# A change to a kernel

A Trainium2 kernel in raw Bass. Each change is traced through the code before it is run; then its result is given, and at the end why.

## The inputs

From the reference program:

~~~python
kernel_name = 'mk_adaln_d1_jaxref_r4_26d60f'
~~~

The reference program's inputs, by name, type and shape:

~~~text
L0_attn_X: float32 [2, 1024, 512]
L0_attn_W_in: float32 [512, 1536]
L0_attn_b_in: float32 [1536]
L0_attn_W_out: float32 [512, 512]
L0_attn_b_out: float32 [512]
L0_attn_gamma: float32 [512]
L0_attn_beta: float32 [512]
L0_ffn_gate_w: float32 [512, 8]
L0_ffn_w_gate: float32 [8, 512, 352]
L0_ffn_w_up: float32 [8, 512, 352]
L0_ffn_w_down: float32 [8, 352, 512]
L0_ffn_sw_gate: float32 [512, 704]
L0_ffn_sw_up: float32 [512, 704]
L0_ffn_sw_down: float32 [704, 512]
L0_c: float32 [2, 512]
L0_wmod: float32 [512, 3072]
~~~

## The kernel

This version passes the check below. Parts that the changes do not touch are left out, as marked.

~~~python
import numpy as np
import concourse.bass as bass
from concourse import mybir
from contextlib import ExitStack
F32, F32R, I32 = mybir.dt.float32, mybir.dt.float32r, mybir.dt.int32
ALU, ACT, AX = mybir.AluOpType, mybir.ActivationFunctionType, mybir.AxisListType
P = 128
B, S, D = 2, 1024, 512
T = B * S
NT = T // P
NB = NT // B
GT = 4
GN = GT * P
NG = T // GN
DC = D // P
Q4 = P // 4
ROT = D // 2
EPS = 1e-5
E, H, HS = 8, 352, 704
SM = [min(P, HS - P * m) for m in range(-(-HS // P))]
RM = [min(P, H - P * m) for m in range(-(-H // P))]
NS, NR = len(SM), len(RM)
CT = 5
CAP = (CT - 1) * P + P // 2
CR = [min(P, CAP - P * j) for j in range(CT)]
ROUNDS = -(-T // CAP)
MORE = 2 * T // (CAP + 1)
ENTRIES = E + MORE + (E + MORE) % 2
COLS = ENTRIES * CT
# ... lines 30 to 35 stand in the diff
BY_VECTOR = ("c1", "mod", "qbias", "a0", "a1")
SLOT_A = {1: ["s1"], 2: ["sin_b"], 3: ["q0"], 4: ["q2"]}
SLOT_B = {0: ["sin_a", "cos_a"], 1: ["c1"], 2: ["cos_b"], 3: ["q1"], 4: ["q3"], 5: ["mod"], 6: ["qbias"], 9: ["a0"]}
def build(nc, X, W_in, b_in, W_out, b_out, gamma, beta, gate_w, w_gate, w_up, w_down,
          sw_gate, sw_up, sw_down, c, wmod, cos_t, sin_t, out):
# ... lines 41 to 46 left out
    with ctx:
        ctx.enter_context(nc.allow_non_contiguous_dma(reason="vectors of a few hundred values"))
        def sem(name):
            return ctx.enter_context(nc.semaphore(name))
        def region(stack):
            return lambda name, shape, dt=F32: stack.enter_context(nc.sbuf_tensor(name, shape, dt))
        sb = region(ctx)
# ... lines 54 to 60 stand in the diff
            al("xt_head", [P, NG // 2, 2 * DC * GN])
            slots = al("slots", [P, 4, 4 * D])
# ... lines 63 to 69 stand in the diff
            ksb = al("ksb", [P, 2, D])
            tq = al("tq", [P, 2, D])
# ... lines 72 to 90 left out
        bc_s = sb("bc_s", [P, B, D])
        bc_c = sb("bc_c", [P, B, D])
# ... lines 93 to 96 left out
        bc_sb, bc_cb, bc_g = bc_s, bc_gb, bc_c
# ... lines 98 to 171 left out
        with ExitStack() as routing:
# ... lines 173 to 178 left out
            both = al("both", [P, NT, E])
# ... lines 180 to 188 left out
        ewst = sb("ewst", [P, 2, NR * D])
# ... lines 190 to 193 left out
        with ExitStack() as one_hot_phase:
            al = region(one_hot_phase)
            hot_row = al("hot_row", [P, HOTS, P], F32R)
            hot_col = al("hot_col", [P, HOTS, 3, COLS], F32R)
            iota_c = al("iota_c", [P, max(P, COLS)])
# ... lines 199 to 204 stand in the diff
        early = slots[:, 0:2, :].rearrange("p s (h n) -> p (s h) n", h=2)
        rawkv = [slots[:, 2 + i, :].rearrange("p (k n) -> p k n", k=DC) for i in range(2)]
        cos, sin = slots[:, 0, 0:S], slots[:, 0, S:2 * S]
        MOD_SLOT = (2, 3, 1, 0)
        bank = [ctx.enter_context(nc.psum_tensor(f"bank{i}", [P, GN], F32)) for i in range(8)]
        T_BANKS, K_BANKS, V_BANKS, W_BANK, MISC_BANK = (0, 1), (2, 4), (3, 5), 6, 7
# ... lines 211 to 216 stand in the diff
            return bank[(6, 7, 0)[t % 3] if t < NT - GT else (6, 7)[t % 2]]
        consts, marks = sem("consts"), sem("marks")
        c_in, small_in, brow_in = sem("c_in"), sem("small_in"), sem("brow_in")
        early_in = [sem(f"early_in{k}") for k in range(DC)]
# ... lines 221 to 227 stand in the diff
        mod_rows, mod_out = sem("mod_rows"), sem("mod_out")
        ga_in, sb_in, cb_in, gb_in = sem("ga_in"), sem("sb_in"), sem("cb_in"), sem("gb_in")
# ... lines 230 to 258 left out
        s_down_mm, s_row = sem("s_down_mm"), sem("s_row")
# ... lines 260 to 262 left out
        ew_hi, ew_lo = sem("ew_hi"), sem("ew_lo")
        gi_ready, si_ready, picked_in = sem("gi_ready"), sem("si_ready"), [sem(f"picked_in{i}") for i in range(2)]
# ... lines 265 to 277 stand in the diff
            j = t % GT
            return xt[:, t // GT, part, :, j * P:(j + 1) * P]
# ... lines 280 to 283 left out
        def _(sp):
            def load_shared_in(k):
                at, full = slice(k * P, (k + 1) * P), HS - SM[-1]
                sp.dma_start(sgraw[:, k, 0:HS], sw_gate[at, :]).then_inc(sg_in[k], 16)
                sp.dma_start(sgraw[:, k, UP_LAST:UP_COL], sw_up[at, full:HS]).then_inc(sg_in[k], 16)
                sp.dma_start(sgraw[:, k, UP_COL:], sw_up[at, 0:full]).then_inc(sg_in[k], 16)
            def load_shared_down():
                full = (NS - 1) * P
                sp.dma_start(sdraw[:, 0:NS - 1, :], sw_down[0:full, :].rearrange("(k p) n -> p k n", p=P))\
                    .then_inc(sd_in, 16)
                for at in (0, SM[-1]):
                    sp.dma_start(sdraw[at:at + SM[-1], NS - 1, :], sw_down[full:HS, :]).then_inc(sd_in, 16)
            def load_x(n):
                if n >= GT:
                    sp.wait_ge(x_read, n - GT + 1)
# ... lines 299 to 305 stand in the diff
                                 src[2 * h * P:2 * (h + 1) * P, :].rearrange("(k p) n -> p k n", k=2)).then_inc(arrives, 16)
            def spread_mod(v, dst, arrives):
                sp.dma_start(dst[:, :, :], mod_d[:, v * D:(v + 1) * D].partition_broadcast(P)).then_inc(arrives, 16)
            for k in range(DC):
                sp.dma_start(early[:, k, :], wmod[k * P:(k + 1) * P, 0:2 * D]).then_inc(early_in[k], 16)
# ... lines 311 to 348 left out
            for v, part in enumerate((1, 0, 0, 1)):
                sp.dma_start(mod_d[:, v * D:(v + 1) * D], mrow[Q4 * v:Q4 * v + B, part, :]).then_inc(mod_out, 16)
# ... lines 351 to 383 left out
            def store_s(t):
                sp.wait_ge(s_row, t + 1)
# ... lines 386 to 388 left out
            def load_expert(w, par, pieces=range(3)):
                e = w if isinstance(w, int) else nc.sync.value_load(ent[0:1, bass.ds(w, 1)], min_val=0, max_val=E - 1)
                before = None if isinstance(w, int) else [sp.snap(3 * w + q - 1) for q in range(3)]
                for q in pieces:
                    slot = (par + q) % 2
# ... lines 394 to 397 left out
                    if q < 2:
                        src = (w_gate, w_up)[q][bass.ds(e, 1), :, :].rearrange("e (k p) n -> p (e k) n", p=P)
                        dst = ewst[:, slot, 0:DC * H].rearrange("p (k n) -> p k n", k=DC)
                        sp.dma_start(dst, src).then_inc(ew_in[q], 16)
                    else:
                        full = H // P
                        dst = ewst[:, slot, 0:full * D].rearrange("p (k n) -> p k n", k=full)
                        src = w_down[bass.ds(e, 1), 0:full * P, :].rearrange("e (k p) n -> p (e k) n", p=P)
                        sp.dma_start(dst, src).then_inc(ew_in[q], 16)
# ... lines 407 to 428 left out
        def _(pool):
# ... lines 430 to 498 left out
            def gather(w, par):
                pool.tensor_copy(gi[:, par, :], gidx[:, bass.ds(w * CT, CT)]).then_inc(gi_ready, 1)
                pool.wait_ge(gi_ready, w + 1)
                if not isinstance(w, int):
                    pool.wait_ge(rt_mm, CT * (w - 1))
# ... lines 504 to 510 left out
            def scatter(u, par):
                pool.tensor_copy(si[:, par, :], tab[:, bass.ds(u * CT, CT)]).then_inc(si_ready, 1)
                pool.wait_ge(si_ready, u + 1)
                for j in range(CT):
                    pool.wait_ge(y_ready, CT * u + j + 1 + 1)
                    pool.nop(nofuse=True)
                    pool.indirect_dma_start(out=out, out_offset=bass.IndirectOffsetOnAxis(ap=si[0:CR[j], par, j:j + 1], axis=0),
                                            in_=y[0:CR[j], j, :], in_offset=None, compute_op=ALU.add).then_inc(y_out, 16)
                pool.wait_ge(y_out, 16 * CT * (u + 1))
# ... lines 520 to 539 left out
        def _(act):
            def shared_in_hi(k):
                act.wait_ge(sg_in[k], 48)
                nc.scalar.activation(sgu[:, 0, k, :], sgraw[:, k, :], ACT.Copy).then_inc(sg_hi, 1)
            def shared_down_hi(half):
                act.wait_ge(sd_in, 48)
                at = slice(half * NS // 2, (half + 1) * NS // 2)
                nc.scalar.activation(sd[:, 0, at, :], sdraw[:, at, :], ACT.Copy).then_inc(sd_hi, 1)
# ... lines 548 to 552 left out
            def bias_row_hi(i):
                act.wait_ge(bias_mm, i + 1)
                nc.scalar.activation((bk, bv)[i][:, :], bank[(W_BANK, MISC_BANK)[i]][:, :], ACT.Copy).then_inc(bias_hi, 1)
# ... lines 556 to 561 left out
            def tokens_hi(t):
# ... lines 563 to 565 left out
                nc.scalar.activation(tokens(t, 0), chunked(bank[T_BANKS[t % 2]][:, :]), ACT.Copy).then_inc(t_hi, 1)
            def k_row(t):
# ... lines 568 to 570 left out
                nc.scalar.activation(ksb[:, t % 2, :], bank[K_BANKS[t % 2]][:, :], ACT.Copy).then_inc(k_copied, 1)
# ... lines 572 to 582 left out
            def read_misc(name):
# ... lines 584 to 590 left out
                else:
                    half = slice(0, GT) if name[-1] == "a" else slice(GT, NB)
# ... lines 593 to 598 left out
            def a_rows(b):
                act.wait_ge(w_mm, NB * (b + 1))
                nc.scalar.activation(arow[:, b, :], bank[W_BANK][:, b * ROT:(b + 1) * ROT], ACT.Copy).then_inc(arow_ready, 1)
            def scaled_q(b, k):
# ... lines 603 to 608 left out
                nc.scalar.activation(swq[:, 0, k, :], wqT[:, k, :], ACT.Copy, scale=a_col[:, b, k:k + 1]).then_inc(swq_hi, 1)
            act.wait_ge(c_in, 16 * B)
            nc.scalar.activation(scT[:, :, :], cT[:, :, :], ACT.Silu)
            nc.scalar.activation(scw[:, :, :, :], cT[:, :, :].unsqueeze(3).to_broadcast([P, DC, B, Q4 // B]),
                                 ACT.Silu).then_inc(sc_ready, 1)
            act.wait_ge(first_mm, 1)
            nc.scalar.activation(mrow[:, 0, :], bank[MISC_BANK][:, :], ACT.Copy).then_inc(first_row, 1)
            act.wait_ge(spread_mm, 1)
            nc.scalar.activation(bc_s[:, 0, :], bank[K_BANKS[0]][:, :], ACT.Copy).then_inc(s0_ready, 1)
# ... lines 618 to 627 left out
            for t in range(NT):
# ... lines 629 to 643 left out
                if t in (7, 8):
                    act.wait_ge(wo_in, 32)
                    for k in (2 * (t - 7), 2 * (t - 7) + 1):
                        nc.scalar.activation(wo[:, 0, k, :], rawo[:, k, :], ACT.Copy).then_inc(wo_hi, 1)
# ... lines 648 to 656 left out
            def m_block_hi(b, i):
                act.wait_ge(m32_ready, DC * b + i + 1)
                nc.scalar.activation(mw[:, b, 0, i, :], m32[:, i, :], ACT.Copy).then_inc(m_hi, 1)
# ... lines 660 to 664 left out
            def tokens2_hi(t):
# ... lines 666 to 673 left out
                nc.scalar.activation(tokens(t, 0), src, ACT.Copy).then_inc(t2_hi, 1)
            def read_parts(g):
# ... lines 676 to 678 left out
                nc.scalar.activation(turned, bank[PART_BANK][:, 0:P], ACT.Copy).then_inc(parts_read, 1)
            def s_silu_of(g, m):
# ... lines 681 to 687 left out
                nc.scalar.activation(gbuf[n % 3][0:r, :], bank[gate_banks(g, m)[0]][0:r, :], ACT.Silu).then_inc(s_silu, 1)
            def s_hi_of(g, m):
# ... lines 690 to 694 left out
                nc.scalar.activation(gtS[0:r, m, 0, :], gbuf[n % 3][0:r, :], ACT.Copy).then_inc(s_hi, 1)
# ... lines 696 to 700 left out
            nc.scalar.activation(bh[:, :], junk[:, :], ACT.Copy).then_inc(bh_hi, 1)
# ... lines 702 to 720 left out
            def shared(g):
# ... lines 722 to 729 left out
                s_hi_of(g, NS - 1)
                if not g:
# ... lines 732 to 748 stand in the diff
                    act.wait_ge(rt_mm, CT * w + s + 1)
                    src = bank[RT_BANKS[(par + s) % 2]]
                    if s < DC:
                        nc.scalar.activation(ht[par][:, 0, s, 0:GN], src[:, :], ACT.Copy).then_inc(rt_hi, 1)
                    else:
                        nc.scalar.activation(ht[par][:, 0, :, GN:CAP], chunked(src[:, :])[:, :, 0:CR[-1]],
                                             ACT.Copy).then_inc(rt_hi, 1)
            def select_gb(u, par, j):
                if j == 0:
                    act.wait_ge(wc_ready, u + 1)
# ... lines 759 to 773 stand in the diff
                    act.wait_ge(down_mm, CT * u + 1)
                nc.scalar.activation(gtR[0:r, 0, m, half * HALF:(half + 1) * HALF], gbuf[c % 3][0:r, 0:HALF],
                                     ACT.Copy)\
                    .then_inc(r_hi, 1)
# ... lines 778 to 789 left out
            picked_hi(0, 0, range(CT))
# ... lines 791 to 795 left out
            nc.scalar.preload_act_table(ACT.Silu)
            def pair(first, last):
                for par in range(2):
# ... lines 799 to 806 stand in the diff
                        for j in GB_AT[c]:
# ... lines 808 to 810 left out
                    r_hi_of(u, par, 2 * NR - 1)
                    if ahead:
                        picked_hi(u + 1, 1 - par, ROWS_AT[2 * NR - 1])
# ... lines 814 to 819 left out
        def _(dve):
# ... lines 821 to 825 left out
            def shared_in_lo(k):
                dve.wait_ge(sg_hi, k + 1)
                dve.tensor_tensor(sgu[:, 1, k, :], sgraw[:, k, :], sgu[:, 0, k, :].bitcast(F32), ALU.subtract)\
                    .then_inc(sg_lo, 1)
            def shared_down_lo(half):
                dve.wait_ge(sd_hi, half + 1)
                at = slice(half * NS // 2, (half + 1) * NS // 2)
                dve.tensor_tensor(sd[:, 1, at, :], sdraw[:, at, :], sd[:, 0, at, :].bitcast(F32), ALU.subtract)\
# ... lines 834 to 861 left out
            def tokens_lo(t):
                dve.wait_ge(t_hi, t + 1)
                dve.tensor_tensor(tokens(t, 1), chunked(bank[T_BANKS[t % 2]][:, :]), tokens(t, 0).bitcast(F32),
                                  ALU.subtract).then_inc(t_lo, 1)
            def weights_lo(i, chunks=range(DC)):
                for k in chunks:
                    dve.wait_ge(w_hi, DC * i + k + 1)
                    dve.scalar_tensor_tensor(wkv[:, 1, i, k, :], rawkv[i][:, k, :], gb_col[:, 0, k:k + 1],
                                             wkv[:, 0, i, k, :].bitcast(F32), ALU.mult, ALU.subtract).then_inc(w_lo, 1)
            def bias_rows(i):
                dve.wait_ge(bias_hi, i + 1)
                dve.scalar_tensor_tensor((bk, bv)[i][:, :], (bk, bv)[i][:, :].bitcast(F32), nodd[:, :],
                                         bank[(W_BANK, MISC_BANK)[i]][:, :], ALU.mult, ALU.add).then_inc(bias_ready, 1)
# ... lines 875 to 895 left out
            def read_misc(name):
                src = bank[MISC_BANK]
                dve.wait_ge(misc_mm, MISC.index(name) + 1)
                if name == "c1":
                    dve.tensor_scalar_add(bc_c[:, 1, :], src[:, :], 1.0).then_inc(misc_read, 1)
                elif name == "qbias":
                    dve.wait_ge(bias_in, 32)
                    dve.tensor_tensor(q_col[:, 0, :], src[:, 0:DC], b_col[:, :], ALU.add).then_inc(misc_read, 1)
# ... lines 904 to 911 left out
                else:
                    value, gate = mrow[:, 0, :], mrow[:, 1, :]
# ... lines 914 to 924 left out
            def scaled_q_lo(b, k):
                dve.wait_ge(swq_hi, DC * b + k + 1)
                dve.scalar_tensor_tensor(swq[:, 1, k, :], wqT[:, k, :], a_col[:, b, k:k + 1],
                                         swq[:, 0, k, :].bitcast(F32), ALU.mult, ALU.subtract).then_inc(swq_lo, 1)
# ... lines 929 to 984 left out
            def y_bias(b):
                at = slice(0, P) if b == 0 else slice(Q4, 2 * Q4)
# ... lines 987 to 991 left out
            def y_bias_rows():
                dve.wait_ge(bh_hi, 1)
                dve.scalar_tensor_tensor(bh[:, :], bh[:, :].bitcast(F32), nodd[:, :], junk[:, :],
                                         ALU.mult, ALU.add).then_inc(bh_ready, 1)
            def residual_part(t):
                n, b = NT + t, t // NB
                dve.wait_ge(xh_ready, t + 1)
                dve.scalar_tensor_tensor(u[:, t % 2, :], bc_g[:, b, :], std1[:, t:t + 1], xring[:, n % GT, :],
                                         ALU.add, ALU.mult).then_inc(x_read, 1)
            def second_rows(t):
# ... lines 1002 to 1006 left out
                dve.scalar_tensor_tensor(rows[:, j, :], u[:, t % 2, :], mv1[:, t, 0:1], bank[Y_BANKS[t % 2]][:, :],
                                         ALU.add, ALU.add).then_inc(x2_ready, 1)
                dve.wait_ge(x2_ready, t + 1)
                statistics(rows[:, j, :], mv2[:, t, :], ve[:, 2, t:t + 1], ve3_ready)
            def ffn_rows(t):
# ... lines 1012 to 1018 left out
                dve.scalar_tensor_tensor(hx[:, j, :], hx[:, j, :], rs[:, 2, t:t + 1], bc_sb[:, b, :],
                                         ALU.mult, ALU.add).then_inc(h2_ready, 1)
            def tokens2_lo(t):
                dve.wait_ge(t2_hi, t + 1)
                dve.tensor_tensor(tokens(t, 1), chunked(bank[T2_BANKS[t % 2]][:, :]), tokens(t, 0).bitcast(F32),
                                  ALU.subtract).then_inc(t2_lo, 1)
            def s_mul_of(g, m):
# ... lines 1026 to 1028 left out
                up = bank[gate_banks(g, m)[0]][r:P, :] if r == P // 2 else bank[gate_banks(g, m)[1]][0:r, :]
                dve.tensor_tensor(gbuf[n % 3][0:r, :], gbuf[n % 3][0:r, :], up, ALU.mult)\
                    .then_inc(s_mul, 1)
            def s_lo_of(g, m):
# ... lines 1033 to 1035 left out
                to = gtS[:, m, 1, :] if r == P else gtS[r:P, m, 0, :]
# ... lines 1037 to 1048 left out
            for b in range(B):
                last = dve.tensor_tensor(bc_g[:, b, :], bc_c[:, b, :], bc_ga[:, b, :], ALU.mult)
# ... lines 1051 to 1078 left out
            def one_hots(first, n):
                for i in range(first, min(first + n, PAIRS)):
                    k, t, at = i // NT, i % NT, i % HOTS
                    if i >= HOTS:
                        dve.wait_ge(hot_mm, i - HOTS + 1)
                    col = sl[:, k, t, :]
# ... lines 1085 to 1108 left out
            def shared_rows(g, tiles=range(GT)):
                b = g // (NG // B)
                for j in tiles:
# ... lines 1112 to 1115 left out
                    dve.tensor_tensor(xrow[:, t % 2, :], xrow[:, t % 2, :], srow[:, t % 2, :], ALU.add).then_inc(s_row, 1)
# ... lines 1117 to 1131 left out
            def second_score():
                top(1)
                dve.tensor_tensor(both[:, :, :], oh[:, 0, :, :], oh[:, 1, :, :], ALU.add).then_inc(both_ready, 1)
# ... lines 1135 to 1140 left out
            def slot_counts():
# ... lines 1142 to 1147 left out
                step, at = 1, 1
                while step < NT:
# ... lines 1150 to 1152 left out
                    at, step = 3 - at, 2 * step
                assert at == 1
            def slot_entries():
# ... lines 1156 to 1160 left out
                while step < E:
                    to = 2 if was == 1 else 1
# ... lines 1163 to 1177 left out
                dve.tensor_scalar(loops[:, 1:2], cntf[:, 1:2], 2.0, E - 2.0, ALU.mult, ALU.add).then_inc(loops_ready, 1)
            def slots():
# ... lines 1180 to 1192 left out
                for r in range(2, ROUNDS):
                    link(dve.scalar_tensor_tensor(flat(rd), flat(rr), float(CAP * r), flat(rd), ALU.is_ge, ALU.add))
                link(dve.scalar_tensor_tensor(flat(rr), flat(rd), -float(CAP), flat(rr), ALU.mult, ALU.add))
                link(dve.tensor_single_scalar(flat(qq), flat(rr), float(P), ALU.is_ge))
                for r in range(2, CT):
                    link(dve.scalar_tensor_tensor(flat(qq), flat(rr), float(P * r), flat(qq), ALU.is_ge, ALU.add))
                link(dve.scalar_tensor_tensor(flat(rr), flat(qq), -float(P), flat(rr), ALU.mult, ALU.add))
                link(dve.tensor_scalar(flat(sl), flat(ix), float(CT), float(E * CT), ALU.mult, ALU.add))
                link(dve.tensor_tensor(flat(rd), flat(rd), flat(ahead), ALU.add))
                link(dve.scalar_tensor_tensor(flat(sl), flat(rd), float(CT), flat(sl), ALU.mult, ALU.add))
                link(dve.tensor_tensor(flat(sl), flat(sl), flat(qq), ALU.add))
                link(dve.tensor_copy(flat(wt_hi), flat(wt)))
                dve.tensor_tensor(flat(wt_lo), flat(wt), flat(wt_hi).bitcast(F32), ALU.subtract).then_inc(slots_ready, 1)
                dve.wait_ge(slots_ready, 1)
            def columns():
# ... lines 1208 to 1212 left out
                link(dve.tensor_tensor(wf, wf, src[:, 2, :], ALU.add))
                link(dve.scalar_tensor_tensor(w01[:, 0, :], idf[:, :], 0.0, tab[:, :], ALU.is_equal, ALU.mult))
                link(dve.tensor_tensor(idf[:, :], idf[:, :], w01[:, 0, :], ALU.add))
                link(dve.tensor_scalar_add(idf[:, :], idf[:, :], -1.0))
                dve.tensor_copy(tab[:, :], idf[:, :])
                dve.tensor_scalar_min(gidx[:, :], idf[:, :], float(T - 1))
                link(dve.scalar_tensor_tensor(w01[:, 0, :], idf[:, :], float(S), wf, ALU.is_lt, ALU.mult))
# ... lines 1220 to 1235 stand in the diff
                    dve.wait_ge(rt_hi, CT * w + s + 1)
                    src = bank[RT_BANKS[(par + s) % 2]][:, :]
                    at = (slice(s, s + 1), slice(0, GN)) if s < DC else (slice(0, DC), slice(GN, CAP))
                    src = src.rearrange("p (k t) -> p k t", k=1) if s < DC else chunked(src)[:, :, 0:CR[-1]]
                    dve.tensor_tensor(ht[par][:, 1, at[0], at[1]], src, ht[par][:, 0, at[0], at[1]].bitcast(F32),
                                      ALU.subtract).then_inc(rt_lo, 1)
            def turn_columns(w, par):
                dve.tensor_copy(wc[:, par, :, :], w01[:, :, bass.ds(w * CT, CT)]).then_inc(wc_ready, 1)
            def select_gb(u, par, j):
# ... lines 1245 to 1258 stand in the diff
                    .then_inc(r_lo, 1)
            def expert_rows(u, j, par):
                dve.wait_ge(down_mm, CT * u + j + 1 + 1)
                dve.wait_ge(gsel_ready, CT * u + j + 1)
# ... lines 1263 to 1265 left out
                dve.tensor_tensor(y[0:r, j, :], bank[DOWN_BANKS[(par + j) % 2]][0:r, :], gsel[0:r, j, :], ALU.mult)\
                    .then_inc(y_ready, 1)
# ... lines 1268 to 1293 left out
            for s in range(CT):
# ... lines 1295 to 1304 left out
            def pair(first, last):
                for par in range(2):
# ... lines 1307 to 1313 stand in the diff
                            expert_lo(u + 1, 1 - par, EW_AT[c])
# ... lines 1315 to 1318 left out
                    r_lo_of(u, 2 * NR - 1)
                    if ahead:
                        picked_lo(u + 1, 1 - par, ROWS_AT[2 * NR - 1])
# ... lines 1322 to 1325 left out
                    for j in range(CT):
# ... lines 1327 to 1331 left out
        def _(pe):
            def product3(dst, a, b, first, last):
                nc.tensor.matmul(dst, a[0], b[0], start=first, stop=False)
                nc.tensor.matmul(dst, a[0], b[1], start=False, stop=False)
                return nc.tensor.matmul(dst, a[1], b[0], start=False, stop=last)
# ... lines 1337 to 1346 left out
            def spread_row(to, b, i):
                at = b * Q4 // B
                return nc.tensor.matmul(bank[to][:, :], rowsel[:, at:at + 1].to_broadcast([P, P]), mrow[:, i, :],
                                        start=True, stop=True)
            def bias_row(i):
                to = bank[(W_BANK, MISC_BANK)[i]]
# ... lines 1353 to 1367 left out
            def kv_matmul(t, i):
                to = bank[(K_BANKS, V_BANKS)[i][t % 2]][:, :]
# ... lines 1370 to 1373 left out
                for k in range(DC):
                    if t == 0:
                        pe.wait_ge(w_lo, DC * i + k + 1)
                    product3(to, [tokens(t, s)[:, k, :] for s in range(2)], [wkv[:, s, i, k, :] for s in range(2)],
# ... lines 1378 to 1380 left out
                nc.tensor.matmul(to, pairs4[:, :].to_broadcast([P, P]), (bk, bv)[i][:, :], start=False, stop=True)\
                    .then_inc((k_mm, v_mm)[i], 1)
            def misc(name):
                n = MISC.index(name)
                to = bank[W_BANK if name == "cos_a" else MISC_BANK]
# ... lines 1386 to 1391 left out
                elif name[0:3] in ("sin", "cos"):
                    src = cos if name[0] == "s" else sin
                    pe.wait_ge(sincos if name[0] == "s" else sinsq, 1)
                    for j in range(GT):
                        at = (j + (GT if name[-1] == "b" else 0)) * P
                        last = nc.tensor.transpose(to[:, j * P:(j + 1) * P], src[:, at:at + P], ident[:, :])
                elif name == "qbias":
                    for m in range(DC):
                        for k in range(DC):
                            last = nc.tensor.matmul(to[:, m:m + 1], q_columns(k, m), gb_col[:, 1, k:k + 1],
                                                    start=k == 0, stop=k == DC - 1)
                elif name[0] == "q":
                    pe.wait_ge(wq_in, 32)
# ... lines 1405 to 1412 stand in the diff
                                                    slots[:, MOD_SLOT[k], v * D:(v + 1) * D],
                                                    start=k == 0, stop=k == DC - 1)
                else:
# ... lines 1416 to 1418 left out
                    for two in range(2):
                        nc.tensor.matmul(to[:, 0:2], arow[:, b, two:ROT:2], asel[:, 2 * two:2 * two + 2],
                                         start=two == 0, stop=two == 1)
                    for half in range(2):
                        last = nc.tensor.matmul(to[:, 2 + half:3 + half], arow[:, b, half * P:(half + 1) * P],
# ... lines 1424 to 1427 left out
            def weighted_sums(t):
                b, at = t // NB, t % 2
# ... lines 1430 to 1433 left out
                parts = (prod[:, at, D:], prod[:, at, ROT:D], tq[:, at, ROT:], tq[:, at, 0:ROT])
                for k, part in enumerate(parts):
                    last = nc.tensor.matmul(quarter(bank[W_BANK], k)[:, b * ROT:(b + 1) * ROT],
                                            wtok[:, t:t + 1].to_broadcast([P, Q4]), part,
# ... lines 1438 to 1488 left out
            def shared_gate_up(g, chunks=range(NS)):
                for m in chunks:
# ... lines 1491 to 1501 left out
                    gate, up = gate_banks(g, m)
# ... lines 1503 to 1523 left out
            def shared_down(g, pairs=range(GT // 2)):
                for pair in pairs:
                    for chunks in (range(NS - 1), range(NS - 1, NS)):
                        for j in (2 * pair, 2 * pair + 1):
                            t = GT * g + j
                            if chunks[0] == 0 and t >= 3:
                                pe.wait_ge(s_row, t - 2 if t < NT - GT else t - 1)
                            for m in chunks:
                                if j == 0 or m == NS - 1:
                                    pe.wait_ge(s_lo, NS * g + m + 1)
                                part = slice(j * P, (j + 1) * P)
                                if m < NS - 1:
                                    product3(s_down_bank(t)[:, :], [gtS[:, m, s, part] for s in range(2)],
                                             [sd[:, s, m, :] for s in range(2)], m == 0, False)
                                else:
                                    for s in range(2):
                                        last = nc.tensor.matmul(s_down_bank(t)[:, :], gtS[:, m, 0, part], sd[:, s, m, :],
# ... lines 1541 to 1547 left out
            def turn_rows(w, par, steps):
                for s in steps:
                    if s == 0:
                        if isinstance(w, int):
                            pe.wait_ge(cols_ready, 1)
                        pe.wait_ge(picked_in[par], 8 * CT * (w + 2 - par))
                    if not isinstance(w, int) or s >= 2:
                        pe.wait_ge(rt_lo, CT * w + s - 1)
                    for i in range(DC):
                        j, k = (i, s) if s < DC else (DC, i)
                        last = nc.tensor.transpose(bank[RT_BANKS[(par + s) % 2]][:, i * P:(i + 1) * P],
                                                   picked[par][:, j, k * P:(k + 1) * P], ident[:, :])
# ... lines 1560 to 1576 stand in the diff
            def expert_down(u, par):
                pe.wait_ge(ew_lo, 3 * u + 3)
                for j in range(CT):
                    if j == 0:
                        pe.wait_ge(r_lo, 2 * NR * u + NR + 1)
                    if j == 2:
# ... lines 1583 to 1592 stand in the diff
                if t >= 2:
# ... lines 1594 to 1596 left out
                for k in range(DC):
                    product3(to, [tokens(t, s)[:, k, :] for s in range(2)], [mw[:, b, s, k, :] for s in range(2)],
# ... lines 1599 to 1601 left out
                nc.tensor.matmul(to, pair1[:, b:b + 1].to_broadcast([P, P]), bh[:, :], start=False, stop=True)\
# ... lines 1603 to 1693 left out
~~~

## The check

Each version is built for the chip and then run in the instruction-level simulator with its race detector on. The run must end, and the outputs must be finite and agree with the reference within bounds. A version can fail by a data race, a semaphore race, a deadlock, NaN or inf, wrong values, a read of memory that it has not written, or a refusal by the build. The simulator fills memory that was never written with NaN and refuses most reads of bytes that still belong to an earlier tile. The race detector takes semaphore waits and drains, with what follows from them, as order. Queue order serves between TensorE's matmuls and transposes, except in the row-tile case below; on another engine it does not order a compute instruction's write after an earlier compute instruction's read, whatever the distance. It also counts as data races, when nothing orders them, two engines on one PSUM bank and 32-partition quadrant, reads included; two matmuls from different row tiles of one tiling mode into one bank and quadrant; and two Pool instructions in which different Q7 cores both read or both write the same 16 partitions, the cores being counted from each operand's start partition. A wait on an engine's compute instruction covers its earlier compute instructions. Most reads of SBUF or PSUM bytes last written under another tensor's name are refused, padding included.

## Change 1, to the kernel above

~~~diff
--- before.py
+++ after.py
@@ -30,6 +30,11 @@
 PAIRS = 2 * NT
 HOTS = 3
 HALF = CAP // 2
+WHOLE = H // P * P
+LAST = H - WHOLE
+EXTRA = P - LAST
+REST = LAST - EXTRA
+M_OF = (NR - 1,) + tuple(range(NR - 1))
 EW = 2 * DC * H + NR * D
 Y_CHUNKS = {8: 0, 10: 1, 12: 2, 14: 3}
 MISC = ["sin_a", "cos_a", "s1", "c1", "sin_b", "cos_b", "q0", "q1", "q2", "q3", "mod", "qbias", "a0", "a1"]
@@ -54,7 +59,7 @@
         with ExitStack() as r_phase:
             al = region(r_phase)
             picked0 = al("picked0", [P, CT, D])
-            ew0 = al("ew0", [P, 2, EW], F32R)
+            ew0 = al("ew0", [P, 2 * EW], F32R)
             ht0 = al("ht0", [P, 2, DC, CAP], F32R)
         with ExitStack() as start:
             al = region(start)
@@ -63,7 +68,7 @@
         xt = sb("xt", [P, NG, 2, DC, GN], F32R)
         with ExitStack() as r_phase:
             al = region(r_phase)
-            ew1 = al("ew1", [P, 2, EW], F32R)
+            ew1 = al("ew1", [P, 2 * EW], F32R)
             picked1 = al("picked1", [P, CT, D])
         with ExitStack() as a_phase:
             al = region(a_phase)
@@ -199,6 +204,7 @@
             id1 = al("id1", [P, NT])
         hx = sb("hx", [P, GT, D])
         gbuf = [bc_s[:, 0, :], bc_c[:, 0, :], bc_ga[:, 1, :]]
+        both_g, both_u = bc_s[:, 1, 0:HALF], bc_c[:, 1, 0:HALF]
         turned = lg[:, :, :].rearrange("p t e -> p (t e)")
         wt, rr, sl, wt_lo = [turned[:, 2 * NT * i:2 * NT * (i + 1)].rearrange("p (k t o) -> p k t o", k=2, o=1)
                              for i in range(4)]
@@ -211,6 +217,7 @@
         M_BANKS, H_BANKS = ((0, 1, 2, 3), (4, 5, 0, 1)), (7, 6)
         Y_BANKS, T2_BANKS, LG_BANK, PART_BANK = (2, 3), (6, 7), 1, 0
         GATE_BANKS, UP_BANKS, DOWN_BANKS, RT_BANKS = (2, 4), (3, 5), (6, 7), (0, 1)
+        REST_BANKS = DOWN_BANKS
         def gate_banks(g, m):
             return (GATE_BANKS[m % 2], UP_BANKS[m % 2]) if g or m >= DC else (GATE_BANKS[1], UP_BANKS[1])
         def s_down_bank(t):
@@ -221,7 +228,7 @@
         kv_in = [sem(f"kv_in{i}") for i in range(2)]
         table_in, gw_in, wq_in, wo_in = sem("table_in"), sem("gw_in"), sem("wq_in"), sem("wo_in")
         bias_in, bout_in = sem("bias_in"), sem("bout_in")
-        mod_in = [sem(f"mod_in{k}") for k in range(DC)]
+        mod_in = sem("mod_in")
         x_in = [sem(f"x_in{j}") for j in range(GT)]
         sg_in = [sem(f"sg_in{k}") for k in range(DC)]
         sd_in = sem("sd_in")
@@ -265,13 +272,23 @@
         wc_ready, gs_ready, gsel_ready = sem("wc_ready"), sem("gs_ready"), sem("gsel_ready")
         rt_mm, rt_hi, rt_lo = sem("rt_mm"), sem("rt_hi"), sem("rt_lo")
         gu_mm, r_silu, r_mul, r_hi, r_lo = sem("gu_mm"), sem("r_silu"), sem("r_mul"), sem("r_hi"), sem("r_lo")
+        r_sum, u_sum, r_both = sem("r_sum"), sem("u_sum"), sem("r_both")
         down_mm, y_ready, y_out, added = sem("down_mm"), sem("y_ready"), sem("y_out"), sem("added")
         ew, ht, picked = (ew0, ew1), (ht0, ht1), (picked0, picked1)
         TURN_AT = [(0, 0, 1), (0, NS - 1, 0), (0, NS - 1, 1), (1, 0, 2), (1, 0, 3)]
         EW_AT = {0: 0, 1: 1, 3: 2}
         ROWS_AT = [(), (0, 1), (), (2, 3), (), (4,)]
         GB_AT = [(), (), (0,), (), (1, 2), (3,), (4,)]
-        EW_PART = [(0, DC * H), (DC * H, 2 * DC * H), (2 * DC * H, EW)]
+        PACKED, EW_DOWN = 4 * DC * WHOLE, 4 * DC * H
+        def whole_columns(ew, s, q):
+            at = (2 * s + q) * DC * WHOLE
+            return ew[:, at:at + DC * WHOLE].rearrange("p (k n) -> p k n", k=DC)
+        def packed_columns(ew):
+            return ew[:, PACKED:EW_DOWN].rearrange("p (k n) -> p k n", k=DC)
+        def down_columns(ew, s, r, at, n):
+            return ew[0:r, EW_DOWN + s * NR * D + at:EW_DOWN + s * NR * D + at + n]
+        def raw_columns(slot):
+            return ewst[:, slot, 0:DC * H].rearrange("p (k n) -> p k n", k=DC)
         def tile_rows(ap, t):
             return ap[t * P:(t + 1) * P, :]
         def tokens(t, part):
@@ -299,7 +316,7 @@
                 sp.dma_start(xring[:, n % GT, :], tile_rows(X, n % NT)).then_inc(x_in[n % GT], 16)
             def load_mod(k):
                 dst = slots[:, MOD_SLOT[k], :]
-                sp.dma_start(dst, wmod[k * P:(k + 1) * P, 2 * D:6 * D]).then_inc(mod_in[k], 16)
+                sp.dma_start(dst, wmod[k * P:(k + 1) * P, 2 * D:6 * D]).then_inc(mod_in, 16)
             def load_square(dst, src, arrives):
                 for h in range(2):
                     sp.dma_start(dst[:, 2 * h:2 * h + 2, :],
@@ -732,17 +749,19 @@
                     read_parts(NG - 1)
                     shared_down_hi(1)
             def expert_hi(w, par, q):
-                lo, hi = EW_PART[q]
                 slot = (par + q) % 2
                 act.wait_ge(ew_in[q], (16 if q < 2 else 32) * (w + 1))
                 if not isinstance(w, int):
                     act.wait_ge(down_mm, CT * (w - 1) + 1)
                 if q < 2:
-                    nc.scalar.activation(ew[par][:, 0, lo:hi], ewst[:, slot, 0:hi - lo], ACT.Copy).then_inc(ew_hi, 1)
+                    raw = raw_columns(slot)
+                    nc.scalar.activation(whole_columns(ew[par], 0, q), raw[:, :, 0:WHOLE], ACT.Copy)
+                    nc.scalar.activation(packed_columns(ew[par])[:, :, q * P:q * P + LAST], raw[:, :, WHOLE:H], ACT.Copy)\
+                        .then_inc(ew_hi, 1)
                     return
                 full = H // P * D
-                nc.scalar.activation(ew[par][:, 0, lo:lo + full], ewst[:, slot, 0:full], ACT.Copy)
-                nc.scalar.activation(ew[par][0:RM[-1], 0, lo + full:hi], ewst[0:RM[-1], slot, full:NR * D], ACT.Copy)\
+                nc.scalar.activation(down_columns(ew[par], 0, P, 0, full), ewst[:, slot, 0:full], ACT.Copy)
+                nc.scalar.activation(down_columns(ew[par], 0, RM[-1], full, D), ewst[0:RM[-1], slot, full:NR * D], ACT.Copy)\
                     .then_inc(ew_hi, 1)
             def picked_hi(w, par, steps):
                 for s in steps:
@@ -759,15 +778,24 @@
                     act.wait_ge(y_ready, CT * u + 1)
                 nc.scalar.activation(gsel[:, j, :], bc_gb[:, 1, :], ACT.Copy, scale=wc[:, par, 1, j:j + 1])\
                     .then_inc(gs_ready, 1)
+            def r_both_of(u, c):
+                act.wait_ge(gu_mm, 2 * NR * u + c + 1)
+                act.wait_ge(r_mul, 2 * NR * u + max(c - 2, 0) + 1)
+                for dst, banks in ((both_g, GATE_BANKS), (both_u, UP_BANKS)):
+                    nc.scalar.activation(dst, bank[banks[c % 2]][:, 0:HALF], ACT.Copy).then_inc(r_both, 1)
             def r_silu_of(u, par, c):
-                half, m = divmod(c, NR)
+                half, m = c // NR, M_OF[c % NR]
                 r = RM[m]
-                act.wait_ge(gu_mm, 2 * NR * u + c + 1)
-                act.wait_ge(r_lo, 2 * NR * u + max(c - 2, 0) + 1)
-                nc.scalar.activation(gbuf[c % 3][0:r, 0:HALF], bank[GATE_BANKS[c % 2]][0:r, 0:HALF], ACT.Silu)\
-                    .then_inc(r_silu, 1)
+                gate = bank[GATE_BANKS[c % 2]][0:r, 0:HALF]
+                if m == NR - 1:
+                    act.wait_ge(r_sum, 2 * u + half + 1)
+                    gate = gbuf[c % 3][0:r, 0:HALF]
+                else:
+                    act.wait_ge(gu_mm, 2 * NR * u + c + 1)
+                    act.wait_ge(r_lo, 2 * NR * u + max(c - 2, 0) + 1)
+                nc.scalar.activation(gbuf[c % 3][0:r, 0:HALF], gate, ACT.Silu).then_inc(r_silu, 1)
             def r_hi_of(u, par, c):
-                half, m = divmod(c, NR)
+                half, m = c // NR, M_OF[c % NR]
                 r = RM[m]
                 act.wait_ge(r_mul, 2 * NR * u + c + 1 + 1)
                 if c == 0:
@@ -799,8 +827,12 @@
                     u = first + par
                     ahead = not (last and par)
                     for c in range(2 * NR):
+                        if M_OF[c % NR] == NR - 1:
+                            r_both_of(u, c)
+                            if c:
+                                r_hi_of(u, par, c - 1)
                         r_silu_of(u, par, c)
-                        if c:
+                        if c and M_OF[c % NR] < NR - 1:
                             r_hi_of(u, par, c - 1)
                         if ahead and c in EW_AT:
                             expert_hi(u + 1, 1 - par, EW_AT[c])
@@ -1220,16 +1252,22 @@
                 link(dve.scalar_tensor_tensor(wf, idf[:, :], float(S), wf, ALU.is_ge, ALU.mult))
                 dve.drain().then_inc(cols_ready, 1)
             def expert_lo(w, par, q):
-                lo, hi = EW_PART[q]
                 slot = (par + q) % 2
                 dve.wait_ge(ew_hi, 3 * w + q + 1)
-                parts = [(P, lo, hi, 0)]
-                if q == 2:
+                if q < 2:
+                    raw, packed = raw_columns(slot), packed_columns(ew[par])
+                    dve.tensor_tensor(whole_columns(ew[par], 1, q), raw[:, :, 0:WHOLE],
+                                      whole_columns(ew[par], 0, q).bitcast(F32), ALU.subtract)
+                    dve.tensor_tensor(packed[:, :, q * P + LAST:(q + 1) * P], raw[:, :, H - EXTRA:H],
+                                      packed[:, :, q * P + REST:q * P + LAST].bitcast(F32), ALU.subtract)
+                    last = dve.tensor_tensor(packed[:, :, 2 * P + q * REST:2 * P + (q + 1) * REST],
+                                             raw[:, :, WHOLE:WHOLE + REST],
+                                             packed[:, :, q * P:q * P + REST].bitcast(F32), ALU.subtract)
+                else:
                     full = H // P * D
-                    parts = [(P, lo, lo + full, 0), (RM[-1], lo + full, hi, full)]
-                for r, a, z, at in parts:
-                    last = dve.tensor_tensor(ew[par][0:r, 1, a:z], ewst[0:r, slot, at:at + z - a],
-                                             ew[par][0:r, 0, a:z].bitcast(F32), ALU.subtract)
+                    for r, at, n in ((P, 0, full), (RM[-1], full, D)):
+                        last = dve.tensor_tensor(down_columns(ew[par], 1, r, at, n), ewst[0:r, slot, at:at + n],
+                                                 down_columns(ew[par], 0, r, at, n).bitcast(F32), ALU.subtract)
                 last.then_inc(ew_lo, 1)
             def picked_lo(w, par, steps):
                 for s in steps:
@@ -1245,14 +1283,27 @@
                 dve.wait_ge(gs_ready, CT * u + j + 1)
                 dve.scalar_tensor_tensor(gsel[:, j, :], bc_gb[:, 0, :], wc[:, par, 0, j:j + 1], gsel[:, j, :],
                                          ALU.mult, ALU.add).then_inc(gsel_ready, 1)
-            def r_mul_of(u, c):
-                half, m = divmod(c, NR)
+            def summed(dst, both, at, par, c):
+                rest = bank[REST_BANKS[(par + c // NR) % 2]]
+                dve.tensor_tensor(dst[0:REST, 0:HALF], both[0:REST, 0:HALF], rest[at:at + REST, 0:HALF], ALU.add)
+                return dve.tensor_tensor(dst[REST:LAST, 0:HALF], both[REST:LAST, 0:HALF], both[LAST:P, 0:HALF], ALU.add)
+            def r_mul_of(u, c, par):
+                half, m = c // NR, M_OF[c % NR]
                 r = RM[m]
+                up = bank[UP_BANKS[c % 2]]
+                if m == NR - 1:
+                    dve.wait_ge(r_lo, 2 * NR * u + max(c - 2, 0) + 1)
+                    dve.wait_ge(r_both, 4 * u + 2 * half + 1)
+                    summed(gbuf[c % 3], both_g, 0, par, c).then_inc(r_sum, 1)
+                    dve.wait_ge(r_both, 4 * u + 2 * half + 2)
+                    up = both_u
+                    summed(up, up, REST, par, c).then_inc(u_sum, 1)
+                    dve.wait_ge(u_sum, 2 * u + half + 1)
                 dve.wait_ge(r_silu, 2 * NR * u + c + 1)
-                dve.tensor_tensor(gbuf[c % 3][0:r, 0:HALF], gbuf[c % 3][0:r, 0:HALF], bank[UP_BANKS[c % 2]][0:r, 0:HALF], ALU.mult)\
+                dve.tensor_tensor(gbuf[c % 3][0:r, 0:HALF], gbuf[c % 3][0:r, 0:HALF], up[0:r, 0:HALF], ALU.mult)\
                     .then_inc(r_mul, 1)
             def r_lo_of(u, c):
-                half, m = divmod(c, NR)
+                half, m = c // NR, M_OF[c % NR]
                 r, at = RM[m], slice(half * HALF, (half + 1) * HALF)
                 dve.wait_ge(r_hi, 2 * NR * u + c + 1)
                 dve.tensor_tensor(gtR[0:r, 1, m, at], gbuf[c % 3][0:r, 0:HALF], gtR[0:r, 0, m, at].bitcast(F32), ALU.subtract)\
@@ -1307,7 +1358,7 @@
                     u = first + par
                     ahead = not (last and par)
                     for c in range(2 * NR):
-                        r_mul_of(u, c)
+                        r_mul_of(u, c, par)
                         if c:
                             r_lo_of(u, c - 1)
                         if ahead and c in EW_AT:
@@ -1405,8 +1456,7 @@
                     for k in range(DC):
                         last = nc.tensor.transpose(to[:, k * P:(k + 1) * P], q_columns(k, int(name[1])), ident[:, :])
                 elif name == "mod":
-                    for k in range(DC):
-                        pe.wait_ge(mod_in[k], 16)
+                    pe.wait_ge(mod_in, 16 * DC)
                     for k in range(DC):
                         for v in range(4):
                             last = nc.tensor.matmul(to[Q4 * v:Q4 * v + B, :], scT[:, k, :],
@@ -1560,17 +1610,34 @@
                     last.then_inc(rt_mm, 1)
             def expert_gate_up(u, par, ahead=True):
                 for c in range(2 * NR):
-                    half, m = divmod(c, NR)
+                    half, m = c // NR, M_OF[c % NR]
                     r, at = RM[m], slice(half * HALF, (half + 1) * HALF)
                     if c == 0:
                         pe.wait_ge(rt_lo, CT * u + CT)
                         pe.wait_ge(ew_lo, 3 * u + 2)
-                    pe.wait_ge(r_mul, 2 * NR * u + max(c - 1, 0) + 1)
-                    for i, to in enumerate((GATE_BANKS, UP_BANKS)):
+                    if c > 1 and M_OF[c % NR - 2] == NR - 1:
+                        pe.wait_ge(r_both, 4 * u + 2 * half + 2)
+                    else:
+                        pe.wait_ge(r_mul, 2 * NR * u + max(c - 1, 0) + 1)
+                    tok = [ht[par][:, s, :, at] for s in range(2)]
+                    if m == NR - 1:
+                        packed = packed_columns(ew[par])
+                        for i, to in enumerate((GATE_BANKS, UP_BANKS)):
+                            for k in range(DC):
+                                for part in ((0, 1), (1, 0))[k > 0]:
+                                    n = r if part else P
+                                    nc.tensor.matmul(bank[to[c % 2]][0:n, 0:HALF], packed[:, k, i * P:i * P + n], tok[part][:, k, :],
+                                                     start=k == 0 and not part, stop=k == DC - 1 and not part)
+                        pe.wait_ge(s_row, NT)
                         for k in range(DC):
-                            col = (i * DC + k) * H + m * P
-                            last = product3(bank[to[c % 2]][0:r, 0:HALF], [ew[par][:, s, col:col + r] for s in range(2)],
-                                            [ht[par][:, s, k, at] for s in range(2)], k == 0, k == DC - 1)
+                            last = nc.tensor.matmul(bank[REST_BANKS[(par + half) % 2]][:, 0:HALF], packed[:, k, 2 * P:3 * P],
+                                                    tok[0][:, k, :], start=k == 0, stop=k == DC - 1)
+                    else:
+                        for i, to in enumerate((GATE_BANKS, UP_BANKS)):
+                            for k in range(DC):
+                                last = product3(bank[to[c % 2]][0:r, 0:HALF],
+                                                [whole_columns(ew[par], s, i)[:, k, m * P:m * P + r] for s in range(2)],
+                                                [tok[s][:, k, :] for s in range(2)], k == 0, k == DC - 1)
                     last.then_inc(gu_mm, 1)
                     if ahead:
                         turn_rows(u + 1, 1 - par, ROWS_AT[c])
@@ -1583,10 +1650,10 @@
                         pe.wait_ge(r_lo, 2 * NR * (u + 1) + 1)
                     pe.wait_ge(y_ready, CT * u + max(j - 1, 0) + 1)
                     for m in range(NR):
-                        r, col = RM[m], 2 * DC * H + m * D
+                        r = RM[m]
                         last = product3(bank[DOWN_BANKS[(par + j) % 2]][0:CR[j], :],
                                         [gtR[0:r, s, m, j * P:j * P + CR[j]] for s in range(2)],
-                                        [ew[par][0:r, s, col:col + D] for s in range(2)], m == 0, m == NR - 1)
+                                        [down_columns(ew[par], s, r, m * D, D) for s in range(2)], m == 0, m == NR - 1)
                     last.then_inc(down_mm, 1)
             def y_matmul(t):
                 b, to = t // NB, bank[Y_BANKS[t % 2]][:, :]
~~~

### Trace

1. The hunks, in order.
 - Constants: WHOLE=256, LAST=96, EXTRA=32, REST=64, M_OF=(2,0,1).
 - `ew0`, `ew1`: [P, 2, EW] becomes [P, 2 * EW].
 - `both_g`, `both_u`: views of `bc_s` and `bc_c`, 288 columns each.
 - `REST_BANKS = DOWN_BANKS`, banks 6 and 7.
 - `mod_in`: four semaphores become one, in `load_mod` and in the PE wait.
 - New semaphores `r_sum`, `u_sum`, `r_both`; new view helpers over `ew`.
 - ACT: `expert_hi`, new `r_both_of`, `r_silu_of`, `r_hi_of`, and the pair loop.
 - DVE: `expert_lo`, new `summed`, `r_mul_of`, `r_lo_of`.
 - PE: `expert_gate_up` with packed products, and `expert_down` addressing.

2. Layout of `ew`. EW = 2·4·352 + 3·512 = 4352, so 2·EW = 8704. PACKED = 4·4·256 = 4096 and EW_DOWN = 16·352 = 5632. The packed part has 1536 = 4·384 columns, or 3·P per k. The down part is 2·1536 and ends at 8704. The size is unchanged and the views do not overlap.

3. Contents of the packed part. For gate (q=0), columns 0:96 get the high part of H columns 256:352. Columns 96:128 get `raw[:, :, H - EXTRA:H]` (320:352) minus packed 64:96, the matching high part. Columns 256:320 get the low part of 256:320 against packed 0:64. For up (q=1) these are 128:224, 224:256 and 320:384. All 384 columns are written before `ew_lo` reaches 3u+2, which PE waits for. The reads are covered.

4. Arithmetic of the packed matmuls. At k=0, part 0 has start and writes 128 rows. Part 1 adds to rows 0:96. For k>0 the order is 1, then 0, and stop falls on the last 128-row product. Rows 0:96 hold hi·hi + hi·lo, and rows 96:128 hold lo·hi for outputs 64:96. The rest bank holds gate lo·hi for outputs 0:64 in rows 0:64 and the same for up in rows 64:128. Adding rest[at:at+64] and rows 96:128 gives the three products. The values are right.

5. `mod_in`. Four DMAs bring 16 each and the only printed wait is `pe.wait_ge(mod_in, 16 * DC)` = 64, the full count. An intermediate value is never used, so sharing is sound.

6. Does the handshake at c=0 and c=3 close on itself? ACT `r_both_of(u, 3)` waits `gu_mm` 6u+4 and `r_mul` 6u+2. It then runs `r_hi_of(2)`, needing `r_mul` 6u+4, which is trip 2. `r_mul` carries a base of 1. DVE in `r_mul_of(3)` waits `r_lo` 6u+2, which its own trip 1 gave, as `r_lo` carries a base of 1 as well. It then waits `r_both`, adds, increments `r_sum` and waits `r_silu`. ACT reaches silu after `r_hi_of(2)` and waits `r_sum` 2u+2. There is no cycle. The in-place `both_u` is read after the `u_sum` wait, and `both_g` is rewritten only after trip 0's multiply. This closes.

7. Gate and up banks. PE c=2 reuses the banks of c=0 after `r_both` 4u+2, both copies. c=5 waits 4u+4. c=3 has M_OF[-2]=0 and waits `r_mul` 6u+3, trip 1. Each reuse follows its last reader.

8. Operands of `summed`. The first line adds `both[0:REST, 0:HALF]` (SBUF, partition 0) and `rest[at:at + REST, 0:HALF]` (PSUM). One input is from each memory, and only one is from PSUM, so the start partitions may differ. The second line is:
 `dve.tensor_tensor(dst[REST:LAST, 0:HALF], both[REST:LAST, 0:HALF], both[LAST:P, 0:HALF], ALU.add)`.
 Here `both` is `both_g` = `bc_s[:, 1, 0:HALF]` or `both_u` = `bc_c[:, 1, 0:HALF]`. `bc_s` and `bc_c` come from `sb(...)`, which is `nc.sbuf_tensor`. Input 0 starts at partition 64 and input 1 at partition 96.

9. Is such an instruction accepted? The Trainium skill, on the Vector engine, states that the compiler back end compares the start partitions of the SBUF inputs of a `tensor_tensor` and refuses the instruction with NCC_IBIR297 when they differ. 64 and 96 differ, on both calls, for every expert and half. The copy by `r_both_of` put columns `0:HALF` of the bank in SBUF, so neither input remains in PSUM to exempt it. By contrast `s_mul_of` takes `up` at `[r:P]` straight from PSUM beside an SBUF input at 0. The refusal follows from operands fixed at build time.

10. The other new operands. ACT and DVE weight splits have inputs starting at partition 0. `whole_columns` slices are 3-D with partitions in dim 0. The add with output 64:96 has its output on input 0's partitions. Nothing else here differs in start partition between SBUF inputs.

11. Who last read the rest bank? For u, half 0, it is `REST_BANKS[par]`. In u-1 (parity 1-par), `expert_down` j=3 used DOWN_BANKS[(1-par+3)%2], the same bank, and `expert_rows` j=3 reads it on DVE. Down j=4 waits `y_ready` CT(u-1)+4, which with a base of 1 covers j=0..2 only. At c=0 of u, PE waits `rt_lo` 5u+5, `ew_lo` 3u+2, `r_mul` 6u+1 and `s_row` NT. Each of the DVE increments they need stands before the `for j in range(CT)` loop of u-1 in the printed order. None covers the read of j=3.

12. What follows from step 11. At u=1, half 0, a TensorE write and a VectorE read of one bank and its quadrants appear unordered, if PE runs down(u-1) just before gate_up(u). The calling lines of PE are left out, so this stays a probable race. For c=3 the bank is that of j=4, and `r_mul` 6u+3 comes from DVE after those rows, so it closes. `expert_down` j=0 waits `r_lo` 6u+4, issued after the sums of c=3, and so is safe.

13. Remaining addressing in `expert_down`: `down_columns(ew[par], s, r, m * D, D)` reads m=2 on 96 rows only, which is what both splits wrote. With M_OF the first half still finishes all three chunks by c=2. This holds.

14. Weighing. The addition in `summed` has two SBUF inputs at partitions 64 and 96. It is met when the kernel is built, before any run, and does not depend on a schedule. The rest-bank race of step 11 would come only in a run, and rests partly on unseen lines. The forecast is a refusal by the build at `both[REST:LAST]` + `both[LAST:P]`.

Verdict before the run: the build refuses it (chance of passing: 6 in 100).

### Result

The version failed with a data race.

~~~text
PsumBankConflict: PSUM bank conflict (core 0): PE WRITE(bank7) and the earlier DVE READ(bank7) both use PSUM bank 7, partitions 0-31, and nothing orders them: the earlier instruction is DVE instruction #768 and engine PE is only synchronized with DVE instructions through #767.
Prior Instruction I-3652 : DVE TensorTensor wait:S[gsel_ready]>=R[DVE_tmp_3621] out=[dt.float32@y_set+1536:[[2560, 128], [1, 512]]] in=[dt.float32@bank7_set:[[512, 128], [1, 512]], dt.float32@gsel_set+1536:[[2560, 128], [1, 512]]] op=AluOpType.mult  update:S[y_ready]++1
Current Instruction I-6695 :  PE Matmult wait:S[s_row]>=16 out=[dt.float32@bank7_set:[[512, 128], [1, 288]]] in=[dt.float32r@ht1_set:[[4608, 128], [1, 288]], dt.float32r@ew1_set+4352:[[8704, 128], [1, 128]]] start_tensor_calc=True stop_tensor_calc=False tile_size=(128, 128) tile_position=(0, 0) 
~~~

## Trying a fix

Steps 11 and 12 found it: DVE #768 is `expert_rows` j=3 of u=0 reading bank 7, and PE's bank-7 write is u=1's rest product, synchronized only through #767. PE needs a `y_ready` wait there; `CT * u + 1` covers every row of u-1.

~~~diff
--- before.py
+++ after.py
@@ -1630,4 +1630,5 @@
                                                      start=k == 0 and not part, stop=k == DC - 1 and not part)
                         pe.wait_ge(s_row, NT)
+                        pe.wait_ge(y_ready, CT * u + 1)
                         for k in range(DC):
                             last = nc.tensor.matmul(bank[REST_BANKS[(par + half) % 2]][:, 0:HALF], packed[:, k, 2 * P:3 * P],
~~~

With its base of 1, `y_ready` reaches 5u+1 only after `expert_rows` j=4 of u-1, so the rest write follows both DVE reads of banks 6 and 7. PE has likely issued all of down(u-1) by then, so no cycle appears. The open risk is the base increment: it must come before the first gate and up products end, and its line is left out. A second, hidden fault is also possible. Chance of passing: 87 in 100.

The patched version passed the check.

The run confirms that the new wait orders the rest write after the previous expert's rows and closes no cycle; the patched version was not run on a chip. It cures the race. At half 0, `CT * u` would cover j=3, so overlap with row j=4 is given up. The base increment need not "come before the first gate and up products end": it only may not depend on PE's later work. PE's order of calls was guessed.

## Why change 1 failed

One PSUM bank and quadrant may not be accessed by two engines without order, by the check's rules and the Trainium skill's PSUM page. Before the change only `expert_down` reused these banks in the expert phase, behind its own `y_ready` wait. On a chip, overlap raises `PSUM_COLLISION` with wrong reads, and an early write would destroy the down product (not run).

The trace in hindsight. Steps 11 and 12 reached the reported pair, but step 14 put it second. Step 9 went wrong: it took "refuses the instruction with NCC_IBIR297" as a stage of this check, without establishing that its build runs that verifier. The version reached the simulator, so this build accepted `both[REST:LAST, 0:HALF], both[LAST:P, 0:HALF]`. Step 14 built its forecast on that. The patched version keeps those lines, so whether the compiler back end would refuse them remains open.

The engine rule also had to be applied. The skill's hang clause needs an exposed later instruction. After the first such add, the next Vector instruction reads SBUF from partition 0 while the last start quadrant was 2, so it is held. After the second comes the wait on `u_sum`. No hang follows from that model.

Step 14 also gave the race too little weight. The printed waits already left the read of j=3 uncovered; PE's order of calls rested on left-out lines.

To carry over. When a change gives a PSUM bank a second user, compare the waits before each user's first access, their base values included, with the last access to that bank by another engine in the use before it, reads and writes alike. Before ranking a compiler refusal first, establish that the check applies that refusal.
